# A change to a kernel

A Trainium2 kernel in raw Bass. Each change is traced through the code before it is run; then its result is given, and at the end why.

## The inputs

From the reference program:

~~~python
kernel_name = 'mk_xattn_ffn_d4_seqx_r8_e91ff7'
~~~

The reference program's inputs, by name, type and shape:

~~~text
x: float32 [128, 64, 128]
ctx_1024: float32 [128, 64, 128]
mask_Bx1xSxS2_if1: int32 [128, 1, 64, 64]
mask_Bx1x1xS2_bk0: bool [128, 1, 1, 64]
mask_Bx1xSxS2_ik1: int32 [128, 1, 64, 64]
mask_BxSxS2_ik1: int32 [128, 64, 64]
L0_xattn_W_q: float32 [128, 128]
L0_xattn_b_q: float32 [128]
L0_xattn_W_k: float32 [128, 128]
L0_xattn_b_k: float32 [128]
L0_xattn_W_v: float32 [128, 128]
L0_xattn_b_v: float32 [128]
L0_xattn_W_o: float32 [128, 128]
L0_xattn_b_o: float32 [128]
L0_ffn_gate_w: float32 [128, 8]
L0_ffn_gate_b: float32 [8]
L0_ffn_expert_w: float32 [8, 128, 128]
L0_ffn_expert_b: float32 [8, 128]
L1_xattn_Wq: float32 [128, 128]
L1_xattn_Wk: float32 [128, 128]
L1_xattn_Wv: float32 [128, 128]
L1_xattn_Wo: float32 [128, 128]
L1_xattn_rel_bias: float32 [16, 32]
L1_ffn_gate_w: float32 [2, 128]
L1_ffn_w1: float32 [2, 128, 512]
L1_ffn_b1: float32 [2, 512]
L1_ffn_w2: float32 [2, 512, 128]
L1_ffn_b2: float32 [2, 128]
L1_ffn_sw1: float32 [128, 512]
L1_ffn_sb1: float32 [512]
L1_ffn_sw2: float32 [512, 128]
L1_ffn_sb2: float32 [128]
L2_xattn_Wq: float32 [128, 128]
L2_xattn_bq: float32 [128]
L2_xattn_Wk: float32 [128, 128]
L2_xattn_bk: float32 [128]
L2_xattn_Wv: float32 [128, 128]
L2_xattn_bv: float32 [128]
L2_xattn_Wo: float32 [128, 128]
L2_xattn_bo: float32 [128]
L2_ffn_router_w: float32 [7, 128]
L2_ffn_routing_bias: float32 [7]
L2_ffn_sw1: float32 [352, 128]
L2_ffn_sw2: float32 [128, 352]
L2_ffn_sw3: float32 [352, 128]
L2_ffn_ew1: float32 [7, 352, 128]
L2_ffn_ew2: float32 [7, 128, 352]
L2_ffn_ew3: float32 [7, 352, 128]
L3_xattn_gamma: float32 [128]
L3_xattn_beta: float32 [128]
L3_ffn_Wq: float32 [4, 128, 128]
L3_ffn_bq: float32 [4, 128]
L3_ffn_Wk: float32 [4, 128, 128]
L3_ffn_bk: float32 [4, 128]
L3_ffn_Wv: float32 [4, 128, 128]
L3_ffn_bv: float32 [4, 128]
L3_ffn_Wg1: float32 [128, 128]
L3_ffn_bg1: float32 [128]
L3_ffn_Wg2: float32 [128, 4]
L3_ffn_bg2: float32 [4]
L3_ffn_Wo: float32 [128, 128]
L3_ffn_bo: float32 [128]
~~~

## The kernel

This version passes the check below. Parts that the changes do not touch are left out, as marked.

~~~python
from contextlib import ExitStack
import math
import numpy as np
import concourse.bass as bass
from concourse import mybir
ALU = mybir.AluOpType
ACT = mybir.ActivationFunctionType
AX = mybir.AxisListType
F32 = mybir.dt.float32
F32R = mybir.dt.float32r
BF16 = mybir.dt.bfloat16
I32 = mybir.dt.int32
U8 = mybir.dt.uint8
P = 128
S = 64
B2 = 2
H = 16
DH = P // H
RING = 4
EPS = 1e-5
MASKED = -(2.0 ** 100)
def wait(eng, sem, n, last=None):
    if isinstance(n, int):
        if last is not None:
            n = min(n, last)
        if n <= 0:
            return
    eng.wait_ge(sem, n)
# ... lines 29 to 51 left out
    c.sb = lambda name, shape, dt=F32: ctx.enter_context(nc.sbuf_tensor(name, shape, dt))
# ... lines 53 to 121 left out
def layernorm_scales(c, name, sems):
    with ExitStack() as ctx:
# ... lines 124 to 129 left out
        def _(dve):
# ... lines 131 to 134 left out
            dve.scalar_tensor_tensor(out=diff, in0=diff, scalar=P / 4.0, in1=diff,
                                     op0=ALU.mult, op1=ALU.mult).then_inc(step, 1)
# ... lines 137 to 139 left out
            dve.tensor_scalar(var, var, 1.0 / P, EPS, ALU.mult, ALU.add).then_inc(var_made, 1)
            dve.wait_ge(root_made, 1)
            dve.reciprocal(c.rstd[:, :], diff).then_inc(step, 1)
            dve.wait_ge(step, 6)
            dve.scalar_tensor_tensor(out=c.nmr[:, :], in0=mean, scalar=-0.5, in1=c.rstd[:, :],
                                     op0=ALU.mult, op1=ALU.mult).then_inc(step, 1)
# ... lines 146 to 150 left out
def attention(c, name, sems, w, linear=False, mask=None, key_mask=False, rel=None, scale=1.0,
              ctxT=None, q_bias=None, k_bias=None, v_bias_col=None, v_bias_row=None, out_bias=None,
# ... lines 153 to 156 left out
    masked = mask is not None
    with ExitStack() as ctx:
        sb = lambda n, shape, dt=F32: ctx.enter_context(nc.sbuf_tensor(f"{name}_{n}", shape, dt))
        pb = lambda n, shape: ctx.enter_context(nc.psum_tensor(f"{name}_{n}", shape, F32))
        sem = lambda n: sems(f"{name}_{n}")
        xhat = sb("xhat", [P, RING, NE, P])
        xT = sb("xT", [P, RING, NE, P])
        ctx_sb = None if moe else sb("ctxT", [P, RING, P])
        still = sb("still", [P, RING, P])
        flat = sb("flat", [P, RING, P])
        wide = sb("wide", [P, RING, B2, 4, S])
        Pr = sb("probs", [P, 2, H, S])
# ... lines 169 to 176 stand in the diff
            M_raw = sb("mask_raw", [P, RING, S], U8 if key_mask else I32)
            if linear:
                keep = sb("keep", [P, RING, S])
                fill = sb("fill", [P, RING, S])
# ... lines 181 to 187 stand in the diff
        psOY = pb("OY", [P, 512])
        ctx_loaded = [] if moe else [sem(f"ctx_loaded{r}") for r in range(RING)]
        mask_loaded = [sem(f"mask_loaded{r}") for r in range(RING)] if masked else []
        xn_made = sem("xn_made") if moe else None
        if linear:
            v_part, v_part_made = sb("v_part", [P, H, DH]), sem("v_part_made")
        xhat_made, xT_done, xT_kept = sem("xhat_made"), sem("xT_done"), sem("xT_kept")
        qk_done, qk_kept, v_done, v_kept = sem("qk_done"), sem("qk_kept"), sem("v_done"), sem("v_kept")
        wide_made, mask_made, s_rows, s_done = sem("wide_made"), sem("mask_made"), sem("s_rows"), sem("s_done")
        max_made, less_made, p_made = sem("max_made"), sem("less_made"), sem("p_made")
        pt0_done, pt1_done, pt0_kept, pt1_kept = sem("pt0_done"), sem("pt1_done"), sem("pt0_kept"), sem("pt1_kept")
        o_done, rden_made, on_made = sem("o_done"), sem("rden_made"), sem("on_made")
        oT_done, oT_kept, y_done = sem("oT_done"), sem("oT_kept"), sem("y_done")
        x_based, x_summed, stats_made, zeroed = sem("x_based"), sem("x_summed"), sem("stats_made"), sem("zeroed")
        def at(i, r, lag):
            u = i - lag
            if not isinstance(u, int) or 0 <= u < NT:
                yield u, (r - lag) % RING
# ... lines 206 to 209 left out
        def _(sp):
            def step(i, r):
                for u, s in at(i, r, 0):
                    if not moe:
                        wait(sp, v_done, u - 3)
                        sp.dma_start(ctx_sb[:, s, :], ctxT[:, bass.ds(u * P, P)]).then_inc(ctx_loaded[s], 16)
                    if masked:
                        wait(sp, mask_made, u - 3)
                        if key_mask:
                            for b in range(B2):
                                sp.dma_start(M_raw[S * b:S * b + S, s, :],
                                             mask[bass.ds(u * B2 + b, 1), :].broadcast_to([S, S])
                                             ).then_inc(mask_loaded[s], 16)
                        else:
                            sp.dma_start(M_raw[:, s, :], mask[bass.ds(u * P, P), :]).then_inc(mask_loaded[s], 16)
            if not moe or masked:
# ... lines 226 to 241 stand in the diff
                for u, s in at(i, r, 3):
                    wait(pool, qk_kept, u + 1)
                    wait(pool, s_done, u - 3)
                    pool.tensor_tensor(
                        wide[:, s],
                        flat[:, s, :].rearrange("p (b n) -> p b n", b=B2).unsqueeze(2).broadcast_to([P, B2, 4, S]),
                        c.head_of_row[:, :].unsqueeze(1).unsqueeze(3).broadcast_to([P, B2, 4, S]),
                        ALU.mult).then_inc(wide_made, 1)
            run_steps(pool, NT, DEPTH, RING, step)
        @block.tensor
        def _(pe):
            def step(i, r):
                for u, s in at(i, r, 4):
# ... lines 255 to 268 left out
                    for order, g in enumerate((0, 2, 1, 3)):
                        if order >= 2:
                            pe.wait_ge(s_rows, 2 * u + order - 1)
                        for b in range(B2):
                            mm = pe.matmul(psS[S * b:S * b + S, 256 * g:256 * g + 256],
                                           still[32 * g:32 * g + 32, s, S * b:S * b + S],
                                           wide[32 * g:32 * g + 32, s, b].rearrange("p j n -> p (j n)"),
                                           start=order < 2 and (linear or not masked), stop=True,
                                           skip_group_check=True)
                        if order < 2:
                            mm.then_inc(s_rows, 1)
                    mm.then_inc(s_done, 1)
# ... lines 281 to 287 stand in the diff
                                src = xT[:, s, e, :] if moe else ctx_sb[:, s, :]
                                mm = pe.matmul(o, src[:, b * S:b * S + S],
                                               w["v"][:, e, :].rearrange("k (g h d) -> k g h d", g=8, h=2)[:, :, h, :],
                                               start=b == 0 and e == 0, stop=e == NE - 1, skip_group_check=True)
                    mm.then_inc(v_done, 1)
                for u, s in at(i, r, 1):
                    wait(pe, xhat_made, u + 1)
                    wait(pe, xT_kept, u)
                    for e in range(NE):
                        mm = pe.transpose(psT[:, P * e:P * e + P], xhat[:, s, e, :], c.ident[:, :])
                    mm.then_inc(xT_done, 1)
                for u, s in at(i, r, 7):
# ... lines 300 to 306 stand in the diff
                        for gj in range(4 * half, 4 * half + 4):
                            mm = pe.transpose(psPT[:, P * gj:P * gj + P],
                                              Pr[:, s % 2, 2 * gj:2 * gj + 2, :].rearrange("p h k -> p (h k)"),
                                              c.ident[:, :])
                        mm.then_inc(done, 1)
                for u, s in at(i, r, 2):
                    wait(pe, xT_kept, u + 1)
                    wait(pe, qk_kept, u)
                    wait(pe, v_kept, u - 1)
                    if not moe:
                        wait(pe, ctx_loaded[s], turns(u, s, 16))
                    for o, key in ((0, "q"), (P, "k")):
                        for e in range(NE):
                            src = ctx_sb[:, s, :] if key == "k" and not moe else xT[:, s, e, :]
# ... lines 321 to 332 stand in the diff
                    wait(pe, pt1_kept, u + 1)
                    for b in range(B2):
                        for gj in range(8):
                            mm = pe.matmul(psO[S * b:S * b + S, 18 * gj:18 * gj + 18],
                                           PT[:, s % 2, gj, S * b:S * b + S],
                                           Vb[:, s, b, gj].rearrange("p h d -> p (h d)"),
                                           start=gj == 0, stop=True, skip_group_check=True)
                    mm.then_inc(o_done, 1)
            run_steps(pe, NT, DEPTH, RING, step)
        @block.scalar
        def _(act):
            act.wait_ge(zeroed, 3)
            def step(i, r):
# ... lines 346 to 352 stand in the diff
                    last.then_inc(v_kept, 1)
                for u, s in at(i, r, 1):
                    wait(act, xT_done, u + 1)
                    wait(act, v_done if moe else qk_done, u - 3)
                    act.activation(xT[:, s].rearrange("p e n -> p (e n)"), psT[:, 0:P * NE], ACT.Copy
                                   ).then_inc(xT_kept, 1)
                for u, s in at(i, r, 7):
                    wait(act, oT_done, u + 1)
                    wait(act, y_done, u - 3)
                    if moe:
                        for b in range(B2):
                            last = act.activation(oT[:, s, S * b:S * b + S], psOY[:, S * b:S * b + S], ACT.Identity,
                                                  bias=moe["v_bias"][:, bass.ds(B2 * u + b, 1)])
                        last.then_inc(oT_kept, 1)
                    elif v_bias_col is not None:
# ... lines 368 to 374 stand in the diff
                                   ).then_inc(pt0_kept, 1)
                for u, s in at(i, r, 2):
# ... lines 377 to 383 stand in the diff
                            act.activation(qd[:, s, cols], psQKV[:, cols], ACT.Identity, scale=scale,
                                           bias=moe["q_bias"][:, bass.ds(B2 * u + b, 1)])
                            last = act.activation(kd[:, s, cols], psQKV[:, P + S * b:P + S * b + S], ACT.Identity,
                                                  bias=moe["k_bias"][:, bass.ds(B2 * u + b, 1)])
                        last.then_inc(qk_kept, 1)
                    elif q_bias is not None:
                        act.activation(qd[:, s, :], psQKV[:, 0:P], ACT.Identity, scale=scale, bias=q_bias)
                        act.activation(kd[:, s, :], psQKV[:, P:2 * P], ACT.Identity, bias=k_bias).then_inc(qk_kept, 1)
                    else:
                        act.activation(qd[:, s, :], psQKV[:, 0:P], ACT.Copy)
                        act.activation(kd[:, s, :], psQKV[:, P:2 * P], ACT.Copy).then_inc(qk_kept, 1)
                if not linear:
                    for u, s in at(i, r, 4):
                        wait(act, less_made, u + 1)
                        wait(act, pt1_done, u - 1)
                        act.activation(Pr[:, s % 2].rearrange("p h n -> p (h n)"),
                                       less[:, s % 2].rearrange("p h n -> p (h n)"), ACT.Exp).then_inc(p_made, 1)
            run_steps(act, NT, DEPTH, RING, step)
        @block.vector
        def _(dve):
            def step(i, r):
                for u, s in at(i, r, 4):
                    wait(dve, s_done, u + 1)
                    S3 = psS[:, :].rearrange("p (h k) -> p h k", k=S)
                    if linear:
                        wait(dve, mask_made, u + 1)
                        wait(dve, p_made, u - 1)
                        dve.tensor_tensor(less[:, s % 2], S3, keep[:, s, :].unsqueeze(1).broadcast_to([P, H, S]),
                                          ALU.mult).then_inc(less_made, 1)
                    else:
                        dve.tensor_reduce(mx[:, s, :], S3, AX.X, ALU.max).then_inc(max_made, 1)
                        wait(dve, max_made, u + 1)
                        wait(dve, p_made, u - 1)
                        dve.tensor_tensor(less[:, s % 2], S3, mx[:, s, :].unsqueeze(2).broadcast_to([P, H, S]),
                                          ALU.subtract).then_inc(less_made, 1)
                for u, s in at(i, r, 0):
                    wait(dve, xT_done, u - 3)
                    if moe:
                        dve.tensor_scalar(moe["xn"][:, s, :], c.x[:, u, :], c.rstd[:, bass.ds(u, 1)],
                                          c.nmr[:, bass.ds(u, 1)], ALU.mult, ALU.add).then_inc(xn_made, 1)
                        wait(dve, xn_made, u + 1)
                        for e in range(NE):
                            last = dve.tensor_scalar(xhat[:, s, e, :], moe["xn"][:, s, :],
                                                     moe["w_tok"][:, u, e:e + 1], None, ALU.mult)
                        last.then_inc(xhat_made, 1)
                    else:
                        dve.tensor_scalar(xhat[:, s, 0, :], c.x[:, u, :], c.rstd[:, bass.ds(u, 1)],
                                          c.nmr[:, bass.ds(u, 1)], ALU.mult, ALU.add).then_inc(xhat_made, 1)
# ... lines 432 to 434 left out
                if masked:
                    for u, s in at(i, r, 2):
                        wait(dve, mask_loaded[s], turns(u, s, 32 if key_mask else 16))
                        if linear:
                            wait(dve, p_made, u - 3)
                            dve.tensor_scalar(keep[:, s], M_raw[:, s], 0.0, None, ALU.not_equal)
                            dve.tensor_scalar(fill[:, s], M_raw[:, s], 0.0, 1e-9, ALU.is_equal, ALU.mult
                                              ).then_inc(mask_made, 1)
                        else:
# ... lines 444 to 450 stand in the diff
                                    ).then_inc(pt1_kept, 1)
                for u, s in at(i, r, 8):
                    wait(dve, y_done, u + 1)
                    if out_bias is not None:
                        wait(dve, x_based, u + 1)
                    dve.tensor_tensor(c.x[:, u, :], psOY[:, P:2 * P], c.x[:, u, :], ALU.add).then_inc(x_summed, 1)
                    wait(dve, x_summed, u + 1)
                    dve.bn_stats(c.stats[:, u, :], c.x[:, u, :]).then_inc(stats_made, 1)
                for u, s in at(i, r, 6):
                    wait(dve, o_done, u + 1)
                    wait(dve, oT_done, u - 3)
                    Ov = psO[:, 0:144].rearrange("p (h d) -> p h d", d=DH + 1)
                    if linear:
                        dve.tensor_copy(rden[:, s, :].unsqueeze(2), Ov[:, :, DH:DH + 1]).then_inc(rden_made, 1)
                        wait(dve, rden_made, u + 1)
                        dve.tensor_tensor(v_part[:, :, :], rden[:, s, :].unsqueeze(2).broadcast_to([P, H, DH]),
                                          v_bias_row.rearrange("p (h d) -> p h d", d=DH), ALU.mult
                                          ).then_inc(v_part_made, 1)
                        wait(dve, v_part_made, u + 1)
                        dve.tensor_tensor(On[:, s, :].rearrange("p (h d) -> p h d", d=DH), Ov[:, :, 0:DH],
                                          v_part[:, :, :], ALU.add).then_inc(on_made, 1)
                    else:
                        dve.reciprocal(rden[:, s, :].unsqueeze(2), Ov[:, :, DH:DH + 1]).then_inc(rden_made, 1)
                        wait(dve, rden_made, u + 1)
                        dve.tensor_tensor(On[:, s, :].rearrange("p (h d) -> p h d", d=DH), Ov[:, :, 0:DH],
                                          rden[:, s, :].unsqueeze(2).broadcast_to([P, H, DH]), ALU.mult
                                          ).then_inc(on_made, 1)
            run_steps(dve, NT, DEPTH, RING, step)
            dve.wait_ge(stats_made, NT)
def split_weights(c, name, parts, sems):
    nc = c.nc
    with ExitStack() as ctx:
        staged = [ctx.enter_context(nc.sbuf_tensor(f"{name}_staged{i}", shape, F32))
                  for i, (shape, _, _, _) in enumerate(parts)]
        load_weights(c, [(pick(t), src) for t, (_, loads, _, _) in zip(staged, parts) for pick, src in loads],
                     lambda n: sems(f"{name}_{n}"))
        block = ctx.enter_context(nc.Block())
        hi_made, lo_made = sems(name + "_hi"), sems(name + "_lo")
        @block.scalar
        def _(act):
            for t, (shape, _, hi, lo) in zip(staged, parts):
                act.activation(hi, t[tuple(slice(None) for _ in shape)], ACT.Copy).then_inc(hi_made, 1)
        @block.vector
        def _(dve):
            for i, (t, (shape, _, hi, lo)) in enumerate(zip(staged, parts)):
                dve.wait_ge(hi_made, i + 1)
                dve.tensor_tensor(lo, t[tuple(slice(None) for _ in shape)], hi, ALU.subtract).then_inc(lo_made, 1)
            dve.wait_ge(lo_made, len(parts))
# ... lines 499 to 504 left out
class Front:
    def __init__(self, c, name, ctx, sems):
        nc = c.nc
        self.c = c
        self.xhat = ctx.enter_context(nc.sbuf_tensor(name + "_xhat", [P, 2, GT, P], F32))
        self.xh = ctx.enter_context(nc.sbuf_tensor(name + "_xh", [P, 2, N4], F32R))
        self.xl = ctx.enter_context(nc.sbuf_tensor(name + "_xl", [P, 2, N4], F32R))
        self.psT = ctx.enter_context(nc.psum_tensor(name + "_psT", [P, N4], F32))
        self.xhat_made, self.xT_done = sems(name + "_xhat_made"), sems(name + "_xT_done")
        self.hi_made, self.lo_made = sems(name + "_xh_made"), sems(name + "_xl_made")
    def vector_norm(self, dve, u, s):
        wait(dve, self.xT_done, u - 1)
        for k in range(GT):
            t = u * GT + k
            last = dve.tensor_scalar(self.xhat[:, s, k, :], self.c.x[:, t, :], self.c.rstd[:, bass.ds(t, 1)],
                                     self.c.nmr[:, bass.ds(t, 1)], ALU.mult, ALU.add)
        last.then_inc(self.xhat_made, 1)
    def tensor_transpose(self, pe, u, s):
        wait(pe, self.xhat_made, u + 1)
        wait(pe, self.lo_made, u)
        for k in range(GT):
            last = pe.transpose(self.psT[:, P * k:P * k + P], self.xhat[:, s, k, :], self.c.ident[:, :])
        last.then_inc(self.xT_done, 1)
# ... lines 528 to 534 left out
    def at(i, r, lag):
        u = i - lag
        if not isinstance(u, int) or 0 <= u < NG:
            yield u, (r - lag) % 2
    return at
def gate_logits(c, name, sems, gate, bias, E):
    nc, NG = c.nc, c.NT // GT
    with ExitStack() as ctx:
        f = Front(c, name, ctx, sems)
        lT = ctx.enter_context(nc.sbuf_tensor(name + "_logitsT", [P, 2, N4], F32))
        psL = ctx.enter_context(nc.psum_tensor(name + "_psL", [P, N4], F32))
        psG = ctx.enter_context(nc.psum_tensor(name + "_psG", [P, N4], F32))
# ... lines 547 to 549 left out
        at = steps_of(NG)
# ... lines 551 to 603 left out
def soft_moe(c, name, sems, ew_hi, ew_lo, eb_blocks, E=8, THRESHOLD=0.1, HALF=4):
# ... lines 605 to 630 left out
    with ExitStack() as ctx:
        f = Front(c, name, ctx, sems)
        wq = ctx.enter_context(nc.sbuf_tensor(name + "_w4", [P, 2, GT * E], F32))
        wT = ctx.enter_context(nc.sbuf_tensor(name + "_w4T", [GT * E, 2, P], F32))
        psE = ctx.enter_context(nc.psum_tensor(name + "_psE", [P, 2, E * P], F32))
        psW = ctx.enter_context(nc.psum_tensor(name + "_psW", [P, N4], F32))
        psB = ctx.enter_context(nc.psum_tensor(name + "_psB", [P, N4], F32))
        wq_made, wT_done, wT_kept = sems(name + "_w4_made"), sems(name + "_w4T_done"), sems(name + "_w4T_kept")
        bias_done, bias_summed = sems(name + "_bias_done"), sems(name + "_bias_summed")
        parts = ctx.enter_context(nc.sbuf_tensor(name + "_parts", [P, 2, HALF, P], F32))
# ... lines 641 to 645 left out
        at = steps_of(NG)
# ... lines 647 to 680 left out
        def _(act):
            def step(i, r):
                for k in range(GT):
                    for u, s in at(i, r, 1):
# ... lines 685 to 687 left out
                        for j in range(HALF):
                            e = SUMS + j
                            last = act.activation(parts[:, k % 2, j, :], psE[:, k % 2, P * e:P * e + P], ACT.Copy,
                                                  scale=c.logits[:, t, e:e + 1])
# ... lines 692 to 753 left out
def routed_relu(c, name, sems, gd, w1, b1, w2, out_bias, HC=4):
    nc, NT, NG = c.nc, c.NT, c.NT // GT
    UNITS = 3 * HC
    with ExitStack() as ctx:
        f = Front(c, name, ctx, sems)
        sb = lambda n, shape, dt=F32: ctx.enter_context(nc.sbuf_tensor(f"{name}_{n}", shape, dt))
        pb = lambda n, shape: ctx.enter_context(nc.psum_tensor(f"{name}_{n}", shape, F32))
        sem = lambda n: sems(f"{name}_{n}")
        eh, el = sb("eh", [P, 2, 2, N4], F32R), sb("el", [P, 2, 2, N4], F32R)
# ... lines 763 to 765 left out
        psD, psH, psY, psO = pb("D", [P, N4]), pb("H", [P, 2, N4]), pb("Y", [P, 2, N4]), pb("O", [P, N4])
# ... lines 767 to 769 left out
        used, y_done, y_kept, o_done = sem("used"), sem("y_done"), sem("y_kept"), sem("o_done")
        based, summed, stats_made, split0 = sem("based"), sem("summed"), sem("stats"), sem("split0")
        block = ctx.enter_context(nc.Block())
        at = steps_of(NG)
# ... lines 774 to 781 left out
        def _(pe):
            def second(u, s, q):
# ... lines 784 to 786 left out
                mm = products(pe, psY[:, s, :], w2[0][:, q, :], w2[1][:, q, :], hh[:, q % 3, :], hl[:, q % 3, :],
                              first=q == 0, last=q == UNITS - 1)
                mm.then_inc(used, 1)
            def step(i, r):
                for q in range(UNITS):
# ... lines 792 to 801 stand in the diff
                            second(u, s, q - 3)
                    for u, s in at(i, r, 2):
                        if q < 3:
                            second(u, s, q + UNITS - 3)
                        if q == 4:
                            wait(pe, y_kept, u + 1)
                            wait(pe, summed, u * GT)
                            for k in range(GT):
                                mm = pe.transpose(psO[:, P * k:P * k + P], ysb[:, s, P * k:P * k + P],
                                                  c.ident[:, :])
                            mm.then_inc(o_done, 1)
# ... lines 813 to 819 stand in the diff
            run_steps(pe, NG, 2, 2, step)
        @block.scalar
        def _(act):
            def step(i, r):
                for q in range(UNITS):
                    for u, s in at(i, r, 1):
# ... lines 826 to 829 left out
                        act.activation(h[:, q % 3, :], psH[:, q % 2, :], ACT.Relu, bias=b1[:, q:q + 1]
                                       ).then_inc(h_kept, 1)
                    for u, s in at(i, r, 2):
                        if q == 2:
                            wait(act, used, u * UNITS + UNITS)
                            wait(act, o_done, u - 1)
                            act.activation(ysb[:, s, :], psY[:, s, :], ACT.Copy).then_inc(y_kept, 1)
# ... lines 837 to 854 left out
        def _(dve):
            def step(i, r):
                for q in range(UNITS):
# ... lines 858 to 866 left out
                    for u, s in at(i, r, 2):
# ... lines 868 to 871 left out
                        if q == 5:
                            wait(dve, based, u + 1)
                            wait(dve, o_done, u + 1)
                            for k in range(GT):
                                t = u * GT + k
                                dve.tensor_tensor(c.x[:, t, :], psO[:, P * k:P * k + P], c.x[:, t, :], ALU.add
# ... lines 878 to 883 left out
                    for u, s in at(i, r, 0):
                        if q == 3:
                            f.vector_norm(dve, u, s)
# ... lines 887 to 903 stand in the diff
            dve.wait_ge(stats_made, NT)
def route_tokens(c, name, sems, r, E):
    nc, NT = c.nc, c.NT
    NR = r.groups
    MOST = -(-NT * P // N4)
    with ExitStack() as ctx:
        sb = lambda n, shape, dt=F32: ctx.enter_context(nc.sbuf_tensor(f"{name}_{n}", shape, dt))
# ... lines 911 to 914 left out
        before, one = sb("before", [P, P], BF16), sb("one", [P, P], BF16)
# ... lines 916 to 926 left out
        hot_made, counted, normed, zeroed = sem("hot_made"), sem("counted"), sem("normed"), sem("zeroed")
# ... lines 928 to 946 left out
        def _(sp):
            sp.wait_ge(const, 1)
            for g in range(NR):
                sp.dma_start(r.sorted_x[g * N4:g * N4 + N4, :].rearrange("(t p) d -> p t d", p=P),
                             zero[:, :].rearrange("p (t d) -> p t d", d=P)).then_inc(zeroed, 16)
            sp.wait_ge(zeroed, 16 * NR)
        @block.scalar
        def _(act):
            act.wait_ge(clipped, 1)
            act.activation(L, L, ACT.Sigmoid).then_inc(sig, 1)
            with act.Fori(0, NT) as t:
                act.activation(r.xhat[:, t, :], c.x[:, t, :], ACT.Identity, bias=c.nmr[:, bass.ds(t, 1)],
                               scale=c.rstd[:, bass.ds(t, 1)]).then_inc(normed, 1)
# ... lines 960 to 1021 left out
        sb = lambda n, shape, dt=F32: ctx.enter_context(nc.sbuf_tensor(f"{name}_{n}", shape, dt))
        pb = lambda n, shape: ctx.enter_context(nc.psum_tensor(f"{name}_{n}", shape, F32))
# ... lines 1024 to 1028 left out
        psA, psG, psY, psO = pb("A", [P, 2, N4]), pb("G", [P, 2, N4]), pb("Y", [P, 2, N4]), pb("O", [P, N4])
        a_done, a_kept, h_made = sem("a_done"), sem("a_kept"), sem("h_made")
        hh_made, hl_made, used = sem("hh_made"), sem("hl_made"), sem("used")
        y_kept, o_done, o_kept = sem("y_kept"), sem("o_done"), sem("o_kept")
# ... lines 1033 to 1044 left out
        at = steps_of(NG)
# ... lines 1046 to 1254 left out
        bias = ctx.enter_context(nc.sbuf_tensor(name + "_bias", [P, H, S], F32))
# ... lines 1256 to 1296 left out
            kT, v = sb("ctxT", [P, RING, P]), sb("ctx", [P, RING, P])
# ... lines 1298 to 1306 left out
            zeroed, xhat_made, xT_done, xT_kept = sem("zeroed"), sem("xhat_made"), sem("xT_done"), sem("xT_kept")
            mb_made, s_done, scored, max_made = sem("mb_made"), sem("s_done"), sem("scored"), sem("max_made")
            p_made, pT_done, pT_kept, o_done = sem("p_made"), sem("pT_done"), sem("pT_kept"), sem("o_done")
            den_made, o_kept, stats_made = sem("den_made"), sem("o_kept"), sem("stats")
            block = ctx.enter_context(nc.Block())
            def at(i, r, lag):
                u = i - lag
                if not isinstance(u, int) or 0 <= u < NT:
                    yield u, (r - lag) % RING
# ... lines 1316 to 1442 left out
def mixture_gates(c, name, sems, wg1, bg1, wg2, bg2, bias_w, scratch, moe, scale, E=4, TOP_K=2):
    nc, NT = c.nc, c.NT
    NB = B2 * NT
    with ExitStack() as ctx:
        sb = lambda n, shape, dt=F32: ctx.enter_context(nc.sbuf_tensor(f"{name}_{n}", shape, dt))
        pb = lambda n, shape: ctx.enter_context(nc.psum_tensor(f"{name}_{n}", shape, F32))
# ... lines 1449 to 1562 left out
def program(nc, a, out, NT, stages):
    with ExitStack() as outer:
# ... lines 1565 to 1577 left out
        SC = DH ** -0.5
        def stage(name):
            ctx = ExitStack()
            parts = []
            def sb(n, shape, dt=F32):
                return ctx.enter_context(nc.sbuf_tensor(f"{name}_w_{n}", shape, dt))
# ... lines 1584 to 1613 left out
        if "L0f" in stages:
            free_semaphores()
            ctx, sb, take, parts = stage("L0f")
            with ctx:
# ... lines 1618 to 1620 left out
                eh, el = sb("ew_hi", [P, E * P], F32R), sb("ew_lo", [P, E * P], F32R)
# ... lines 1622 to 1640 left out
                soft_moe(c, "L0f", sems, eh, el, eb[:, :, :].rearrange("p t n -> p (t n)"))
        if "L1a" in stages:
            free_semaphores()
            ctx, sb, take, parts = stage("L1a")
            with ctx:
# ... lines 1646 to 1649 left out
                relative_bias(c, "L1a_rel", sems, a["L1_xattn_rel_bias"],
                              nc.dram_tensor("rel_scratch", [H, 2 * S], F32, kind="Internal").ap(), rel)
                layernorm_scales(c, "L1a", sems)
                attention(c, "L1a", sems, w, mask=a["mask1"], key_mask=True, rel=rel, ctxT=a["ctx_T"])
        if "L1f" in stages:
            free_semaphores()
            ctx, sb, take, parts = stage("L1f")
            with ctx:
                HID = a["L1_ffn_w1"].shape[2]
                HC = HID // P
                U = 3 * HC
                w1h, w1l = sb("w1_hi", [P, 3 * HID], F32R), sb("w1_lo", [P, 3 * HID], F32R)
                w2h, w2l = sb("w2_hi", [P, U, P], F32R), sb("w2_lo", [P, U, P], F32R)
# ... lines 1663 to 1669 stand in the diff
                g = take("gate", [P, 2], a["L1_ffn_gate_w"])
                load_weights(c, parts, lambda n: sems("L1f_" + n))
                with ExitStack() as pctx:
                    gd = pctx.enter_context(nc.sbuf_tensor("L1f_gd", [P, 1], F32))
# ... lines 1674 to 1676 left out
                    def _(dve):
                        run = chain(dve, done)
                        run(dve.tensor_tensor(ob[0][:, :], ob[0][:, :], ob[1][:, :], ALU.add))
                        run(dve.tensor_tensor(ob[0][:, :], ob[0][:, :], ob[2][:, :], ALU.add))
                        run(dve.tensor_tensor(gd[:, :], g[:, 1:2], g[:, 0:1], ALU.subtract))
                        run(dve.tensor_copy(gdh[:, :], gd[:, 0:1].broadcast_to([P, P])))
# ... lines 1683 to 1694 stand in the diff
                routed_relu(c, "L1f", sems, (gdh[:, :], gdl[:, :]), (w1h, w1l), b1, (w2h, w2l), ob[0][:, :], HC)
        if "L2a" in stages:
            free_semaphores()
            ctx, sb, take, parts = stage("L2a")
            with ctx:
                w = projections(take, "L2_xattn_W{}")
                bq, bk = (take(f"b{n}", [P, 1], column(a[f"L2_xattn_b{n}"])) for n in "qk")
                bv = take("bv", [P, P], everywhere(a["L2_xattn_bv"]))
                bo = take("bo", [P, P], everywhere(a["L2_xattn_bo"]))
                bqs = sb("bq_scaled", [P, 1])
# ... lines 1705 to 1711 stand in the diff
            ctx, sb, take, parts = stage("L2f")
            with ctx:
                E = a["L2_ffn_router_w"].shape[1]
                IP = a["L2_ffn_w"].shape[1] // 3
# ... lines 1716 to 1735 left out
        if "L3a" in stages:
            free_semaphores()
            ctx, sb, take, parts = stage("L3a")
            with ctx:
# ... lines 1740 to 1742 left out
                context_attention(c, "L3a", sems, a["ctx"], a["ctx_T"], a["mask3"], gamma[:, :], beta[:, :],
                                  P ** -0.5)
        if "L3f" in stages:
            free_semaphores()
            ctx, sb, take, parts = stage("L3f")
            with ctx:
# ... lines 1749 to 1763 left out
                mixture_gates(c, "L3f_gate", sems, wg1[:, :], bg1[:, :], wg2[:, :], bg2[0:B2 * NT, :], bias_w,
                              nc.dram_tensor("gate_scratch", [P, E], F32, kind="Internal").ap(), moe, SC)
                attention(c, "L3f", sems, w, moe=moe, scale=SC, out_bias=bo[:, :])
        store_x(c, out, sems)
def layout(inp):
    T = np.ascontiguousarray
    d = {}
    d["x"] = inp["x"].reshape(-1, P)
    d["ctx"] = inp["ctx_1024"].reshape(-1, P)
# ... lines 1773 to 1779 stand in the diff
            v = inp[n]
            if n.startswith(("L1_xattn_W", "L2_xattn_W")) or n in ("L2_ffn_router_w", "L1_ffn_gate_w"):
                v = T(v.T)
            if not n.startswith(("L2_ffn_ew", "L2_ffn_sw")):
                d[n] = v
    I = inp["L2_ffn_sw1"].shape[0]
    IC = -(-I // P)
    rows = []
    for w1, w3, w2 in [*zip(inp["L2_ffn_ew1"], inp["L2_ffn_ew3"], inp["L2_ffn_ew2"]),
                       (inp["L2_ffn_sw1"], inp["L2_ffn_sw3"], inp["L2_ffn_sw2"])]:
        up = [np.pad(w.T, ((0, 0), (0, IC * P - I))) for w in (w1, w3)]
# ... lines 1791 to 1806 left out
~~~

## The check

Each version is built for the chip and then run in the instruction-level simulator with its race detector on. The run must end, and the outputs must be finite and agree with the reference within bounds. A version can fail by a data race, a semaphore race, a deadlock, NaN or inf, wrong values, a read of memory that it has not written, or a refusal by the build. The simulator fills memory that was never written with NaN and refuses most reads of bytes that still belong to an earlier tile.

## Change 1, to the kernel above

~~~diff
--- before.py
+++ after.py
@@ -169,8 +169,11 @@
         On = sb("On", [P, RING, P])
         oT = sb("oT", [P, RING, P])
         less = sb("less_max", [P, 2, H, S])
-        PT = sb("probs_T", [P, 2, 8, P])
-        Vb = sb("Vblk", [P, RING, B2, 8, 2, DH + 1])
+        if linear:
+            Vn = sb("V", [P, RING, H, DH + 1])
+        else:
+            PT = sb("probs_T", [P, 2, 8, P])
+            Vb = sb("Vblk", [P, RING, B2, 8, 2, DH + 1])
         mx = sb("mx", [P, RING, H])
         rden = sb("rden", [P, RING, H])
         if masked:
@@ -181,7 +184,7 @@
             else:
                 Mb = sb("mask_bias", [P, RING, S], BF16)
         psS = pb("S", [P, 1024])
-        psPT = pb("PT", [P, 1024])
+        psPT = None if linear else pb("PT", [P, 1024])
         psT = pb("T", [P, 512])
         psQKV = pb("QKV", [P, 512])
         psO = pb("O", [P, 512])
@@ -226,16 +229,19 @@
                 run_steps(sp, NT, DEPTH, RING, step)
         @block.gpsimd
         def _(pool):
-            pool.memset(Vb[:, :, :, :, :, :], 0.0).then_inc(zeroed, 1)
-            pool.wait_ge(zeroed, 1)
-            pool.memset(Vb[0:S, :, :, :, 0, DH:DH + 1], 1.0).then_inc(zeroed, 1)
-            pool.memset(Vb[S:P, :, :, :, 1, DH:DH + 1], 1.0).then_inc(zeroed, 1)
+            if linear:
+                pool.memset(Vn[:, :, :, DH:DH + 1], 1.0).then_inc(zeroed, 3)
+            else:
+                pool.memset(Vb[:, :, :, :, :, :], 0.0).then_inc(zeroed, 1)
+                pool.wait_ge(zeroed, 1)
+                pool.memset(Vb[0:S, :, :, :, 0, DH:DH + 1], 1.0).then_inc(zeroed, 1)
+                pool.memset(Vb[S:P, :, :, :, 1, DH:DH + 1], 1.0).then_inc(zeroed, 1)
             pool.wait_ge(zeroed, 3)
             def step(i, r):
                 if linear:
                     for u, s in at(i, r, 4):
                         wait(pool, less_made, u + 1)
-                        wait(pool, pt1_done, u - 1)
+                        wait(pool, o_done, u - 1)
                         pool.tensor_tensor(Pr[:, s % 2], less[:, s % 2],
                                            fill[:, s, :].unsqueeze(1).broadcast_to([P, H, S]), ALU.add
                                            ).then_inc(p_made, 1)
@@ -281,7 +287,10 @@
                 for u, s in at(i, r, 4):
                     wait(pe, qk_kept, u + 2, NT)
                     wait(pe, v_kept, u)
-                    for b in range(B2):
+                    if linear:
+                        mm = pe.matmul(psQKV[:, 2 * P:3 * P], ctx_sb[:, s, :], w["v"][:, 0, :],
+                                       start=True, stop=True, skip_group_check=True)
+                    for b in range(0 if linear else B2):
                         for h in range(2):
                             o = psQKV[S * h:S * h + S, 256 + S * b:256 + S * b + S].rearrange("p (g d) -> p g d", d=DH)
                             for e in range(NE):
@@ -300,7 +309,7 @@
                     wait(pe, on_made, u + 1)
                     wait(pe, x_summed, u - 1)
                     pe.transpose(psOY[:, 0:P], On[:, s, :], c.ident[:, :]).then_inc(oT_done, 1)
-                for u, s in at(i, r, 5):
+                for u, s in at(i, r, 5) if not linear else ():
                     wait(pe, p_made, u + 1)
                     for half, (kept, done) in enumerate(((pt0_kept, pt0_done), (pt1_kept, pt1_done))):
                         wait(pe, kept, u)
@@ -321,12 +330,23 @@
                             mm = pe.matmul(psQKV[:, o:o + P], w[key][:, e, :], src,
                                            start=o == 0 and e == 0, stop=e == NE - 1, skip_group_check=True)
                     mm.then_inc(qk_done, 1)
+                for u, s in at(i, r, 5) if linear else ():
+                    wait(pe, on_made, u)
+                    wait(pe, v_kept, u + 1)
+                    wait(pe, p_made, u + 1)
                 for u, s in at(i, r, 8):
                     wait(pe, oT_kept, u + 2, NT)
                     wait(pe, x_summed, u)
                     pe.matmul(psOY[:, P:2 * P], oT[:, s, :], w["o"][:, :], start=True, stop=True
                               ).then_inc(y_done, 1)
-                for u, s in at(i, r, 6):
+                for u, s in at(i, r, 5) if linear else ():
+                    for h in range(H):
+                        for b in range(B2):
+                            rows = slice(S * b, S * b + S)
+                            mm = pe.matmul(psO[rows, (DH + 1) * h:(DH + 1) * (h + 1)], Pr[rows, s % 2, h, :],
+                                           Vn[rows, s, h, :], start=h == 0, stop=True, skip_group_check=True)
+                    mm.then_inc(o_done, 1)
+                for u, s in at(i, r, 6) if not linear else ():
                     wait(pe, on_made, u)
                     wait(pe, v_kept, u + 1)
                     wait(pe, pt0_kept, u + 1)
@@ -346,7 +366,10 @@
                 for u, s in at(i, r, 4):
                     wait(act, v_done, u + 1)
                     wait(act, o_done, u - 3)
-                    for h in range(2):
+                    if linear:
+                        last = act.activation(Vn[:, s, :, 0:DH],
+                                              psQKV[:, 2 * P:3 * P].rearrange("p (h d) -> p h d", d=DH), ACT.Copy)
+                    for h in range(0 if linear else 2):
                         last = act.activation(
                             Vb[S * h:S * h + S, s, :, :, h, 0:DH],
                             psQKV[S * h:S * h + S, 256:384].rearrange("p (b g d) -> p b g d", b=B2, g=8), ACT.Copy)
@@ -368,7 +391,7 @@
                         act.activation(oT[:, s, :], psOY[:, 0:P], ACT.Identity, bias=v_bias_col).then_inc(oT_kept, 1)
                     else:
                         act.activation(oT[:, s, :], psOY[:, 0:P], ACT.Copy).then_inc(oT_kept, 1)
-                for u, s in at(i, r, 5):
+                for u, s in at(i, r, 5) if not linear else ():
                     wait(act, pt0_done, u + 1)
                     wait(act, o_done, u - 1)
                     act.activation(PT[:, s % 2, 0:4, :].rearrange("p g n -> p (g n)"), psPT[:, 0:512], ACT.Copy
@@ -377,7 +400,7 @@
                     wait(act, qk_done, u + 1)
                     wait(act, s_done, u - 3)
                     wait(act, wide_made, u - 3)
-                    qd, kd = still, flat
+                    qd, kd = (flat, still) if linear else (still, flat)
                     if moe:
                         for b in range(B2):
                             cols = slice(S * b, S * b + S)
@@ -444,7 +467,7 @@
                             wait(dve, s_done, u - 3)
                             dve.tensor_scalar(Mb[:, s], M_raw[:, s], 0.0, MASKED, ALU.is_equal, ALU.mult
                                               ).then_inc(mask_made, 1)
-                for u, s in at(i, r, 5):
+                for u, s in at(i, r, 5) if not linear else ():
                     wait(dve, pt1_done, u + 1)
                     wait(dve, o_done, u - 1)
                     dve.tensor_copy(PT[:, s % 2, 4:8, :].rearrange("p g n -> p (g n)"), psPT[:, 512:1024]
@@ -792,10 +815,12 @@
                     for u, s in at(i, r, 1):
                         n = u * UNITS + q
                         if q == 0:
+                            wait(pe, f.lo_made, u + 1)
+                        if q == HC:
                             wait(pe, split0, u + 1)
                         wait(pe, h_kept, n - 1)
-                        e = q // HC
-                        xh, xl = (f.xh[:, s, :], f.xl[:, s, :]) if e == 2 else (eh[:, s, e, :], el[:, s, e, :])
+                        e = q // HC - 1
+                        xh, xl = (f.xh[:, s, :], f.xl[:, s, :]) if e < 0 else (eh[:, s, e, :], el[:, s, e, :])
                         products(pe, psH[:, q % 2, :], w1[0][:, q * P:q * P + P], w1[1][:, q * P:q * P + P],
                                  xh, xl).then_inc(h_done, 1)
                         if q >= 3:
@@ -813,7 +838,7 @@
                     for u, s in at(i, r, 0):
                         if q == 5:
                             f.tensor_transpose(pe, u, s)
-                        if q == 7:
+                        if q == 8:
                             wait(pe, f.lo_made, u + 1)
                             wait(pe, masked, 2 * u)
                             products(pe, psD[:, :], gd[0], gd[1], f.xh[:, s, :], f.xl[:, s, :]).then_inc(d_done, 1)
@@ -887,17 +912,16 @@
                         if q == 6:
                             wait(dve, h_done, (u - 1) * UNITS)
                             f.vector_lo(dve, u, s)
-                        for at_q, dst, src in ((8, eh, f.xh), (9, el, f.xl)):
+                        for at_q, dst, src in ((9, eh, f.xh), (10, el, f.xl)):
                             if q == at_q:
                                 wait(dve, d_done, u + 1)
                                 wait(dve, f.lo_made, u + 1)
                                 dve.scalar_tensor_tensor(out=dst[:, s, 1, :], in0=psD[:, :], scalar=0.0,
                                                          in1=src[:, s, :], op0=ALU.is_gt, op1=ALU.mult
                                                          ).then_inc(masked, 1)
-                        if q == 10:
+                        if q == 11:
                             wait(dve, masked, 2 * u + 2)
                             dve.tensor_tensor(eh[:, s, 0, :], f.xh[:, s, :], eh[:, s, 1, :], ALU.subtract)
-                        if q == 11:
                             dve.tensor_tensor(el[:, s, 0, :], f.xl[:, s, :], el[:, s, 1, :], ALU.subtract
                                               ).then_inc(split0, 1)
             run_steps(dve, NG, 2, 2, step)
@@ -1663,7 +1687,7 @@
                 gdh, gdl = sb("gd_hi", [P, P], F32R), sb("gd_lo", [P, P], F32R)
                 b1 = sb("b1", [P, U])
                 for q in range(U):
-                    bias = a["L1_ffn_b1"][q // HC] if q < 2 * HC else a["L1_ffn_sb1"]
+                    bias = a["L1_ffn_b1"][q // HC - 1] if q >= HC else a["L1_ffn_sb1"]
                     parts.append((b1[:, q:q + 1], column(bias[q % HC * P:q % HC * P + P])))
                 ob = [take(f"ob{i}", [P, P], everywhere(v)) for i, v in
                       enumerate((a["L1_ffn_b2"][0], a["L1_ffn_b2"][1], a["L1_ffn_sb2"]))]
@@ -1683,12 +1707,12 @@
                         run(dve.tensor_tensor(gdl[:, :], gd[:, 0:1].broadcast_to([P, P]), gdh[:, :], ALU.subtract))
                 split_weights(c, "L1f_split", [
                     ([P, 3 * HID],
-                     [(lambda t, e=e: t[:, e * HID:e * HID + HID], a["L1_ffn_w1"][e]) for e in range(2)]
-                     + [(lambda t: t[:, 2 * HID:3 * HID], a["L1_ffn_sw1"])], w1h[:, :], w1l[:, :]),
+                     [(lambda t, e=e: t[:, (e + 1) * HID:(e + 2) * HID], a["L1_ffn_w1"][e]) for e in range(2)]
+                     + [(lambda t: t[:, 0:HID], a["L1_ffn_sw1"])], w1h[:, :], w1l[:, :]),
                     ([P, U, P],
-                     [(lambda t, e=e: t[:, e * HC:e * HC + HC, :], a["L1_ffn_w2"][e].rearrange("(c p) d -> p c d", p=P))
+                     [(lambda t, e=e: t[:, (e + 1) * HC:(e + 2) * HC, :], a["L1_ffn_w2"][e].rearrange("(c p) d -> p c d", p=P))
                       for e in range(2)]
-                     + [(lambda t: t[:, 2 * HC:U, :], a["L1_ffn_sw2"].rearrange("(c p) d -> p c d", p=P))],
+                     + [(lambda t: t[:, 0:HC, :], a["L1_ffn_sw2"].rearrange("(c p) d -> p c d", p=P))],
                      w2h[:, :, :], w2l[:, :, :]),
                 ], sems)
                 layernorm_scales(c, "L1f", sems)
@@ -1705,7 +1729,7 @@
                 load_weights(c, parts, lambda n: sems("L2a_" + n))
                 scaled("L2a", bqs[:, :], bq[:, :])
                 layernorm_scales(c, "L2a", sems)
-                attention(c, "L2a", sems, w, linear=True, mask=a["mask2"], scale=SC, ctxT=a["ctx_T"],
+                attention(c, "L2a", sems, w, linear=True, mask=a["mask2_T"], scale=SC, ctxT=a["ctx_T"],
                           q_bias=bqs[:, :], k_bias=bk[:, :], v_bias_row=bv[:, :], out_bias=bo[:, :])
         if "L2f" in stages:
             free_semaphores()
@@ -1773,7 +1797,7 @@
     d["ctx_T"] = T(d["ctx"].T)
     d["mask0"] = inp["mask_Bx1xSxS2_if1"].reshape(-1, S)
     d["mask1"] = inp["mask_Bx1x1xS2_bk0"].reshape(-1, S)
-    d["mask2"] = inp["mask_Bx1xSxS2_ik1"].reshape(-1, S)
+    d["mask2_T"] = T(inp["mask_Bx1xSxS2_ik1"].reshape(-1, S, S).transpose(0, 2, 1)).reshape(-1, S)
     d["mask3"] = inp["mask_BxSxS2_ik1"].reshape(-1, S)
     for n in inp:
         if n[0] == "L":
~~~

### Trace

1. The hunks in diff order.
- 169: linear swaps `PT` and `Vb` for `Vn` [P, RING, H, 9].
- 181: linear drops the two-bank `psPT`.
- 226: GpSimd sets the ones column of `Vn` with `then_inc(zeroed, 3)`; the `Pr` guard becomes `o_done`.
- 281: one full V matmul into `psQKV[:, 256:384]`.
- 300: the lag-5 transposes go for linear.
- 321: linear lag 5 puts its waits before lag 8 and its `psO` matmuls after it; lag 6 goes.
- 346: ScalarE copies V into `Vn`.
- 368, 444: the `PT` copies go.
- 377: q goes to `flat`, k to `still`.
- 792 to 887: routed_relu does the shared expert first and shifts the mask and split one q later.
- 1663, 1683: weights and biases follow that order.
- 1705, 1773: `mask2` becomes `mask2_T`.

2. `Vn` and `zeroed`. The memset writes column 8 of each head; ScalarE writes 0:8. The increment of 3 meets `act.wait_ge(zeroed, 3)` and `pool.wait_ge(zeroed, 3)` in one step. The Trainium skill gives compute increments as 1, as a practice rather than an encoding limit; `then_inc` takes the amount as an argument. Nothing printed refuses 3, so a small doubt stays here.

3. Layout under the swap. `still` holds k and `flat` holds q, so `wide` is q spread by head and `psS` rows are keys of batch b, columns (head, query). Does the mask agree? `mask2_T` is transposed to (batch, key, query) and reshaped to rows S*b + key. It agrees with `keep` and `fill`. The product `Pr[rows, s % 2, h, :]` transposed against `Vn[rows, s, h, :]` gives queries by 9 columns. `psO` column 9*h + 8 is then the sum over keys that `rden` copies. The values hold.

4. PSUM flags. In linear the V matmul has `start=True` and clears the `psQKV` bank bits. q has start and k, right behind it, has none, so k overwrites clear bits. V does not fall between them, being in the lag-4 block. In `psO`, h = 0 starts for b = 0 on partitions 0 to 63 and for b = 1 on 64 to 127, which are separate quadrants, so neither clears the other; later heads use fresh columns. The row tiles of b = 0 and b = 1 write different quadrants, where the Trainium skill (PSUM page) measured collisions only within one bank and quadrant. Closed.

5. `psQKV` between engines. V of unit u waits `qk_kept, u + 2, NT` and `v_kept, u`; q/k of unit u waits `v_kept, u - 1`. At iteration i the lag-2 unit is i-2, so this asks for i-3 V copies, units 0 to i-4, whose last V was issued in the same iteration's lag-4 block. ScalarE's copy there waits `v_done` and `o_done, u - 3`, both earlier work. Closed.

6. Slot reuse of `Pr`. GpSimd for unit u waits `o_done, u - 1`, so units up to u-2 are finished, the last users of slot s % 2. `Vn` has four slots and ScalarE waits `o_done, u - 3`, so unit u-4 is finished. Both hold.

7. The moved lag-5 waits on TensorE. The new lines are `wait(pe, on_made, u)`, `wait(pe, v_kept, u + 1)`, `wait(pe, p_made, u + 1)`, standing before the lag-8 block that issues `.then_inc(y_done, 1)`. The old form had `on_made, u` at lag 6: at iteration i that asked for i-6, met by VectorE's iteration i-1. At lag 5 it asks for i-5, so unit i-6 must be normalised. VectorE handles unit i-6 in iteration i itself, under `at(i, r, 6)`. Does anything on VectorE in iteration i stand before that block and need TensorE's later work?

8. VectorE order in a step: lag 4, lag 0, lag 2, then lag 8, then lag 6. Lag 8 opens with `wait(dve, y_done, u + 1)`, which at iteration i asks for i-7. That count comes from unit i-8, whose `y_done` TensorE issues in iteration i, in the lag-8 block, after the lag-5 waits. The two orders cross.

9. By numbers.
- Iteration 5: u = 0, `on_made` 0, skipped.
- Iteration 6: u = 1, needs `on_made` 1, unit 0. VectorE's lag 8 is empty, its lag 6 waits `o_done` 1, given in iteration 5. Passes.
- Iteration 7: u = 2, needs 2. Lag 8 is still empty on VectorE. Passes.
- Iteration 8: TensorE lag 5 has u = 3 and waits `on_made` >= 3, with 2 reached. Unit 2 belongs to VectorE iteration 8, lag 6. Before it VectorE lag 8, u = 0, waits `y_done` >= 1. Unit 0's output matmul is TensorE iteration 8, lag 8, behind the wait on 3. `y_done` is 0.

Neither can move.

10. Can another route supply either count? For the linear stage `on_made` is raised only by VectorE's lag-6 `ALU.add` instruction, once per unit, after `v_part_made`. `y_done` is raised only in TensorE's lag-8 block. `run_steps` issues each step's body in code order, and a wait on a queue stops what follows it. Unit 3 exists when NT is at least 4; the FFN stages group tiles as `c.NT // GT` with GT tiles per group, and `range(GT)` blocks of P fill the N4 = 512 columns of one bank, so GT is 4 and one group gives four tiles. The cycle is met on every schedule.

11. routed_relu, earlier in the program. q 0 to 3 read `f.xh` after `lo_made, u + 1`; `split0` is awaited at q = HC, before the first `eh` read. The gate product at q = 8 precedes VectorE's waits at 9 and 10, and both subtractions at q = 11 follow `masked, 2 * u + 2`; `split0` rides on the second. `vector_lo` still waits `h_done, (u - 1) * UNITS`, covering the unit that last used the slot. Weight blocks and `b1` agree: block 0 shared, 1 and 2 the experts, with e = q // HC - 1. No crossing is seen here.

12. Weighing. Layout, flags and slots close, and the `zeroed` step of 3 leaves slight doubt. The crossing of `on_made` and `y_done` between TensorE and VectorE at iteration 8 of L2a is certain and does not depend on timing. The run is expected to stop there before any output is compared.

Verdict before the run: it deadlocks (chance of passing: 4 in 100).

### Result

The version deadlocked.

~~~text
DeadlockException: Deadlock detected!
simulate(): machine quiescent with 5 timeline(s) still parked — deadlock:
  Core 0: DVE waits for PE, PE waits for DVE.
  The program has branches, so an instruction said to be still to come may never run.
  Core 0: DVE is stuck at I-11650 (EventSemaphore, just before kernel.py:479): L2a_y_done (Sem138) is 0 and must be >= 1. PE I-10469 (Matmult, kernel.py:340) would add 1, but comes 2 instructions after I-10467, where PE is stuck; 15 more instructions would add to it.
  Core 0: PE is stuck at I-10467 (EventSemaphore, just before kernel.py:340): L2a_on_made (Sem135) is 2 and must be >= 3. DVE I-11659 (TensorTensor, kernel.py:493) would add 1, but comes 5 instructions after I-11650, where DVE is stuck; 13 more instructions would add to it.
  Core 0: PL is stuck at I-10133 (EventSemaphore, just before kernel.py:245): L2a_less_made (Sem127) is 5 and must be >= 6. DVE I-11663 (TensorTensor, kernel.py:434) would add 1, but comes 7 instructions after I-11650, where DVE is stuck; 10 more instructions would add to it.
  Core 0: ACT is stuck at I-11383 (EventSemaphore, just before kernel.py:370): L2a_v_done (Sem120) is 5 and must be >= 6. PE I-10516 (Matmult, kernel.py:291) would add 1, but comes 45 instructions after I-10467, where PE is stuck; 10 more instructions would add to it.
  Core 0: SP is stuck at I-10019 (DMACopy, kernel.py:218): L2a_v_done (Sem120) is 5 and must be >= 6. PE I-10516 (Matmult, kernel.py:291) would add 1, but comes 45 instructions after I-10467, where PE is stuck; 10 more instructions would add to it.
~~~

## Trying a fix

Step 9 names it: PE at I-10467 holds `L2a_on_made` 2, needing 3; DVE at I-11650 holds `L2a_y_done` 0, needing 1. The `on_made` wait guards only `psO`, so it belongs after lag 8, before the lag-5 matmuls. PL, ACT and SP are downstream.

~~~diff
--- before.py
+++ after.py
@@ -332,5 +332,4 @@
                     mm.then_inc(qk_done, 1)
                 for u, s in at(i, r, 5) if linear else ():
-                    wait(pe, on_made, u)
                     wait(pe, v_kept, u + 1)
                     wait(pe, p_made, u + 1)
@@ -341,4 +340,5 @@
                               ).then_inc(y_done, 1)
                 for u, s in at(i, r, 5) if linear else ():
+                    wait(pe, on_made, u)
                     for h in range(H):
                         for b in range(B2):
~~~

At iteration 8 lag 8 now raises `y_done` to 1 first; VectorE then normalises unit 2 and `on_made` reaches 3. The remaining early waits ask only for iteration 7's work. `psO` is still guarded before its first write. No count or space changes. A fault behind the deadlock, such as wrong values from the new layout or a race in left-out lines, is the remaining risk. Chance of passing: 87 in 100.

The patched version passed the check.

The patched version passed, so the moved wait closes the deadlock and no later fault fails the check; it was not run on a chip. The patch cures the fault. It gives up one line of the early placement: the `on_made` wait now stands behind lag 8. The lag-5 matmuls already stood there and already needed VectorE's lag 6 of the same iteration. Putting VectorE's lag 6 ahead of its lag 8 for linear is another place to try a mend.

## Why change 1 failed

The rule comes from the code and the message: each engine meets its waits in queue order, so a wait must not stand ahead of an increment that its own partner needs first. The skill pages name unsatisfiable semaphore waits as a cause of hangs, so a chip would hang too (not run). Before the change TensorE's wait stood at lag 6 and asked for one unit less, which VectorE's previous iteration had supplied.

The trace in hindsight. The verdict was right, and steps 7 to 10 decided it.

Step 1 is loose on the split: only its first subtraction moves, from q = 10 to q = 11; the second, which raises `split0`, stays at q = 11. Step 4's "Closed" on the row tiles goes further than the page it cites. That page measured two row tiles colliding in one bank and quadrant, and its clean runs on different quadrants of one bank were pairs of different engines. It also quotes the vendor that different row tiles may not access one bank at the same time, so this point stays open for a chip.

The doubt in step 2, over `then_inc(zeroed, 3)`, is settled for the check: the program was built, and the patched version passed with that line in it. The skill's first page lists the increment of 1 among its key constraints; that it is only a practice is step 2's own reading. Step 10 rested on the unprinted `run_steps` and a derived GT of 4; the failing run reached `L2a_less_made` 5, so the stage does have a unit 3. The values and layout of step 3 were first compared with the reference in the patched version, which agreed.

To carry over. When a wait is moved ahead on one engine, by its lag or by its place in the step, list the waits that the partner engine must pass before the matching increment. None of them may need an increment that stands behind the moved wait; check this at the first iteration where all the blocks concerned are active.
